# A change to a kernel

A Trainium2 kernel in raw Bass. Each change is traced through the code before it is run; then its result is given, and at the end why.

## The inputs

From the reference program:

~~~python
kernel_name = 'mk_macaron_d1_jaxref_r8_01b902'
~~~

The reference program's inputs, by name, type and shape:

~~~text
L0_attn_x: float32 [1, 1024, 256]
L0_attn_ln1_g: float32 [256]
L0_attn_ln1_b: float32 [256]
L0_attn_ln2_g: float32 [256]
L0_attn_ln2_b: float32 [256]
L0_attn_tm_g: float32 [256]
L0_attn_tm_b: float32 [256]
L0_attn_time_decay: float32 [256]
L0_attn_time_first: float32 [256]
L0_attn_Wk: float32 [256, 256]
L0_attn_Wv: float32 [256, 256]
L0_attn_Wr: float32 [256, 256]
L0_attn_Wo: float32 [256, 256]
L0_attn_bo: float32 [256]
L0_attn_cm_g: float32 [256]
L0_attn_cm_b: float32 [256]
L0_attn_Wck: float32 [256, 1024]
L0_attn_Wcv: float32 [1024, 256]
L0_attn_Wcr: float32 [256, 256]
L0_ffn_norm1_w: float32 [256]
L0_ffn_norm2_w: float32 [256]
L0_ffn_wq: float32 [256, 2048]
L0_ffn_wk: float32 [256, 512]
L0_ffn_wv: float32 [256, 512]
L0_ffn_wo: float32 [2048, 256]
L0_ffn_gate_w: float32 [256, 8]
L0_ffn_w1: float32 [8, 256, 512]
L0_ffn_w3: float32 [8, 256, 512]
L0_ffn_w2: float32 [8, 512, 256]
~~~

## The kernel

This version passes the check below. Parts that the changes do not touch are left out, as marked.

~~~python
from contextlib import ExitStack
import numpy as np
import concourse.bass as bass
from concourse import mybir
F32 = mybir.dt.float32
F32R = mybir.dt.float32r
BF16 = mybir.dt.bfloat16
F16 = mybir.dt.float16
I32 = mybir.dt.int32
U32 = mybir.dt.uint32
ALU = mybir.AluOpType
ACT = mybir.ActivationFunctionType
# ... lines 13 to 15 left out
NT, DC = T // P, D // P
HEADS, KVH, HD = 16, 4, 128
REP = HEADS // KVH
E, F = 8, 512
# ... lines 20 to 46 left out
def group_order(more, opening=False, carry=False):
# ... lines 48 to 50 left out
    blocks = [("kk", 1, DUE["q1"] - DUE["q1_each"])] if opening else []
    blocks += [("q1", k, DUE["q1"] + DUE["q1_each"] * k) for k in range(REP)]
# ... lines 53 to 65 left out
    if opening:
# ... lines 67 to 96 left out
    for n, (w, k, at) in enumerate(blocks):
        before = [(what, *blocks[n - 1][:2]) for what in ("project", "crossed", "straight", "rotated")] if n else [None] * 4
        two = [(what, *blocks[n - 2][:2]) for what in ("rotated",)] if n > 1 else [None]
        free = {"kk": None, "q1": None, "q0": ("scores", 3, REP - 1), "k": ("scores", NT - 1, REP - 1)}[w]
        add("PE", ("project", w, k), 1.39, at, before[0], free, ("w_split", 0, 0) if w in ("q0", "k") else None)
        add("ACT", ("crossed", w, k), 1.22, at, ("project", w, k), before[1], two[0])
        add("DVE", ("straight", w, k), 0.6, at, ("crossed", w, k), before[2])
        add("Pool", ("rotated", w, k), 5.34, at, ("crossed", w, k), ("straight", w, k), before[3])
        if (w, k) == ("q1", REP - 1) and more:
            add("Pool", ("w_split", 0, 0), 5.4, at + 0.1, ("project", w, k), ("rotated", w, k))
    if opening:
# ... lines 108 to 116 left out
    for step in steps:
        if step[0] == "scores" and step[1] == 4:
            later.append((step, ("rotated", "q1", step[2])))
        if step[:2] == ("scores", NT):
            later += [(step, ("rotated", "q0", hd)) for hd in range(REP)] + [(step, ("rotated", "k", 0))]
    for step, before in later:
        steps[step][3].append(before)
    leaves = {"scores": ["exp"], "project": ["straight"], "v": ["v_low"]}
    free_at = dict.fromkeys(("PE", "ACT", "DVE", "Pool"), 0.0)
    done, orders, slots = {}, {e: [] for e in free_at}, []
    while len(done) < len(steps):
        best = None
        for step, (engine, us, at, before) in steps.items():
# ... lines 130 to 132 left out
            if step[0] in leaves and len(slots) >= 2:
                user = slots[-2]
                left = [(what, *user[1:]) for what in leaves[user[0]]]
# ... lines 136 to 139 left out
            if best is None or rank < best[0]:
# ... lines 141 to 145 left out
        if step[0] in leaves:
            slots.append(step)
    return orders, max(done.values())
EARLY = 2
def scores_at(i):
    w = (i + 1) * P
    if w <= HALF:
        return 0, [(0, w)]
    if w - HALF > P:
        return 0, [(0, HALF), (HALF, w)]
    return HALF - w // 2, [(0, w // 2), (w // 2, w)]
DUE = {"q1": 0.52, "q1_each": 0.55, "q0": 12.79, "q0_each": -0.87, "scores": -0.1, "max": 3.51, "exp": -10.28,
       "turn": 0.18, "high": -18.47, "low": 9.71, "values": 14.03, "attn_high": 10.81, "attn_low": 8.77, "out": 2.86,
       "added": -8.89, "project": 0.44, "crossed": 3.72, "straight": -8.98, "rotated": -8.26}
SLACK = {"PE": 0.08, "ACT": 0.49, "DVE": 0, "Pool": 0.19}
def slot_users(order):
    found, n, last = {}, 0, [None, None]
    for step in order["PE"]:
        if step[0] in ("scores", "project") or step == ("v", NT - 1, 0):
            found[step] = (n % 2, last[n % 2])
            last[n % 2] = step
            n += 1
# ... lines 168 to 174 stand in the diff
    def rotate(n):
# ... lines 176 to 183 stand in the diff
        pe += [("scores", i, k) for i in range(EARLY)]
    pe += [("v", 4, 0), ("v", 5, 0)]
    for n in range(blocks):
        act += [("crossed", *_first[n])]
        act += [("qk_high", *_first[n - 1])] if 0 < n < blocks - 1 else []
        act += [("late_sqrt", 0, 0)] if n == 2 else []
        act += [("late_y", t, 0) for t in late] if n == 3 else []
# ... lines 191 to 197 stand in the diff
    dve += [("v_low", 0, 0), ("max", 0, 2), ("late_low", 0, 0), ("max", 1, 2), ("v_low", 1, 0)]
# ... lines 199 to 205 stand in the diff
C_SPARE = C_CHOICE + TOPK * NT
C_PLACE = C_SPARE + NS
C_LEFT = C_PLACE + P
C_TILE = C_LEFT + NT
C_ALL = C_TILE + 24
CHOICES = TOPK * NT
def constants():
    inv = (1.0 / THETA ** (np.arange(0, HD, 2, dtype=np.float32) / np.float32(HD))).astype(np.float32)
    ang = np.arange(T, dtype=np.float32)[None, :] * inv[:, None]
    cos, sin = np.cos(ang).astype(np.float32), np.sin(ang).astype(np.float32)
    rope = np.concatenate([np.concatenate([cos, cos]), np.concatenate([-sin, sin])], axis=1)
    ident = np.eye(P, dtype=np.float32)
    r = np.arange(P)
    mask = np.where(r[None, :] <= r[:, None], 0.0, -BIG).astype(np.float32)
    before = (r[:, None] < r[None, :]).astype(np.float32) / P
    small = np.zeros((P, C_ALL), np.float32)
    e = np.arange(E)
    small[:, C_KEY:C_KEY + E] = E - e
    small[:, C_THR:C_THR + E * E] = np.tile(np.where(e == 0, -1, e), E)
    small[:, C_BEFORE:C_BEFORE + E * E] = (e[None, :] < e[:, None]).ravel()
    small[:, C_SLOT:C_TOKEN] = np.repeat(np.arange(NS), E)
    small[:, C_TOKEN:C_CHOICE] = r[:, None] + P * np.arange(NT)
# ... lines 228 to 237 left out
def macaron(nc, a, out, scratch):
    rows_dram, sum_dram = scratch
    sums = [sum_dram, out.rearrange("a t d -> (a t) d")]
    with ExitStack() as ctx:
# ... lines 242 to 298 left out
            keysT = sb("keysT", [P, 2, T], F32R, c=phase)
# ... lines 300 to 317 left out
        with ExitStack() as phase:
# ... lines 319 to 333 left out
            first = sb("first", [P, E], c=phase)
# ... lines 335 to 367 left out
            cv_low = sb("cv_low", [P, IC, D], F32R, c=phase)
# ... lines 369 to 386 left out
        S = {}
        for name in (
            "square_in consts_in x_in x_read bd_ready onehot_ready ys_low x_sum x_ready stored scales_ready y_dve first_key rope_late x_in_last cols_in n1_in rope_in saved_late qkv_in wo_in saved base_in spare_in halved halves_in added ids_ready "
            "h_ready owner_ready dve_step consts_ready var_ready std_ready y_ready turned xT_ready "
            "w_split wo_split projected_qk v_done_ps wv_in wv_high wv_low cross_ready straight_ready rotated qk_ready v_high v_low "
# ... lines 392 to 400 left out
            "xT_done xT_high xT_low ck_done ck_relu ck_sq kT_high kT_ready cr_done cr_sig cv_done cv_used"
# ... lines 402 to 404 left out
        expert_in = [sem(f"expert_in_{e}") for e in range(E)]
        pair_in = [sem(f"pair_in_{n}") for n in range(NT // 2)]
        PAR = [(NS + 1) // 2, NS // 2]
        x_dram = a["L0_attn_x"].rearrange("a (t p) d -> p (a t) d", p=P)
        sum_tiles = [dst[0:T].rearrange("(t p) d -> p t d", p=P) for dst in sums]
        rows_tiles = rows_dram.rearrange("(t p) d -> p t d", p=P)
        wq_d = a["L0_ffn_wq"].rearrange("(c p) (g n) -> p c g n", p=P, g=KVH)
        wk_d = a["L0_ffn_wk"].rearrange("(c p) (g n) -> p c g n", p=P, g=KVH)
        wv_d = a["L0_ffn_wv"].rearrange("(c p) n -> p c n", p=P)
        wo_d = a["L0_ffn_wo"].rearrange("(g r p) d -> p g r d", p=P, g=KVH)
        def chunks(name):
            return a[name].rearrange("(c p) n -> p c n", p=P)
        def column(name):
            return a[name].rearrange("(c p) -> p c", p=P)
        def softmax_n(gg, i, hd):
            if gg % KVH == 0 and i < EARLY:
                return gg * SOFT + (hd * EARLY + i if hd < REP else EARLY * REP)
            return gg * SOFT + i * REP + hd
        ORDERS = {more: group_order(more, carry=True)[0] for more in (True, False)}
        SECOND = group_order(True, opening=True)[0]
        class Group:
# ... lines 426 to 432 stand in the diff
                    if step[0] == "project":
                        self.qk[step[1:]] = len(self.qk)
            def slot(self, step):
                return self.users[step][0]
            def v_bank(self, t):
                return V_BANK[t] if t < len(V_BANK) else 2 * self.slot(("v", t, 0))
            def terms(self, block):
                n = self.qk[block]
                if self.first:
                    return straight4[:, n % 4, :], crossed4[n % 4]
                r = self.qk0 - len(_first) * (self.gg // KVH + 1) + n
                return straight[:, r % 2, :], crossed[:, r % 2, :]
            def qk_n(self, block):
                return self.qk0 + self.qk[block]
        def out_bank(i, k, order):
            return 6 + (i + k) % 2 if i == NT - 1 and order is ORDERS[False] else 6 + i % 2
        def qk_place(what, k):
            if what in ("k", "kk"):
                return REP * HD, k, keysT[:, :, k * HALF:(k + 1) * HALF]
            half = int(what[1])
            return k * HD, half, queriesT[:, :, k, half * HALF:(half + 1) * HALF]
        block = ctx.enter_context(nc.Block())
        @block.sync
        def _(sp):
# ... lines 457 to 468 left out
            def attention_weights(f):
                def load(g, first=False):
                    gg = f * KVH + g
                    sp.dma_start(w_in[:, :, 0:REP * HD], wq_d[:, :, bass.ds(g, 1), :]).then_inc(S["qkv_in"], 16)
                    sp.dma_start(w_in[:, :, REP * HD:], wk_d[:, :, bass.ds(g, 1), :]).then_inc(S["qkv_in"], 16)
                    if first:
# ... lines 475 to 482 left out
                    if first:
# ... lines 484 to 499 left out
                for g in range(1, KVH):
                    sp.wait_ge(S["w_split"], 2 * (f * KVH + g))
# ... lines 502 to 555 left out
        def _(pool):
# ... lines 557 to 562 left out
            def group(f, g, order):
                grp = Group(f, g, order)
                for what, i, k in order["Pool"]:
                    if what == "wo_split":
                        continue
                    if what == "w_split":
                        pool.wait_ge(S["projected_qk"], grp.qk_n(("q1", REP - 1)) + 1)
                        split(grp.gg + 1, w_qkv, w_in[:], "qkv_in", 32, "w_split")
                        continue
                    _, half, dst = qk_place(i, k)
                    n, (direct, across) = grp.qk_n((i, k)), grp.terms((i, k))
                    pool.wait_ge(S["cross_ready"], n + 1)
                    r = n - len(_first) * (f + 1)
                    pool.tensor_tensor(across, across, rope[:, 1, half * HALF:(half + 1) * HALF], ALU.mult
                                       ).then_inc(S["rotated"], 1)
                    pool.wait_ge(S["rotated"], 3 * r + 1)
                    pool.wait_ge(S["straight_ready"], n + 1)
                    pool.tensor_tensor(dst[:, 0], direct, across, ALU.add).then_inc(S["rotated"], 1)
                    pool.wait_ge(S["rotated"], 3 * r + 2)
                    pool.tensor_tensor(direct, direct, across, ALU.add).then_inc(S["rotated"], 1)
                    pool.wait_ge(S["rotated"], 3 * r + 3)
                    pool.tensor_tensor(dst[:, 1], direct, dst[:, 0].bitcast(F32), ALU.subtract).then_inc(S["qk_ready"], 1)
                if order is SECOND or order is ORDERS[True]:
                    if g:
                        pool.wait_ge(S["out_ps"], 2 * NT * grp.gg)
                    else:
                        pool.wait_ge(S["v_done_ps"], NT * (f + 1))
                    split(grp.gg + 1, w_o[(grp.gg + 1) % 2], wo_in[:], "wo_in", 16, "wo_split")
# ... lines 591 to 608 left out
            def first_weights():
                pool.wait_ge(S["w_split"], 1)
                block = slice(0, REP * HD)
                pool.tensor_tensor(w_qkv[:, 1, :, block], w_in[:, :, block], w_qkv[:, 0, :, block].bitcast(F32), ALU.subtract
                                   ).then_inc(S["w_split"], 1)
            def attention(f):
# ... lines 615 to 619 left out
                pool.wait_ge(S["qk_ready"], 10 * KVH * f + len(_first))
# ... lines 621 to 623 left out
                group(f, 0, SECOND)
                for g in range(1, KVH - 1):
                    group(f, g, ORDERS[True])
                group(f, KVH - 1, ORDERS[False])
# ... lines 628 to 649 left out
                    if tau + 2 < NS:
                        gather(f, tau + 2)
                    if tau == 1:
                        pool.wait_ge(S["halves_in"], 16 * NT * (f + 1))
                    if tau:
                        scatter(f, tau - 1)
            attention(0)
            moe(0)
            attention(1)
            moe(1)
        @block.scalar
        def _(act):
            n_std = [0]
            def sqrt(k=1):
                n_std[0] += 1
                act.wait_ge(S["var_ready"], n_std[0])
                act.activation(std[:, 0:k, :], var[:, 0:k, :], ACT.Sqrt).then_inc(S["std_ready"], 1)
            def group(f, g, order):
                grp = Group(f, g, order)
                gg = grp.gg
                for what, i, k in order["ACT"]:
                    if what == "crossed":
# ... lines 672 to 684 stand in the diff
                                       ).then_inc(S["cross_ready"], 1)
# ... lines 686 to 691 stand in the diff
                        act.activation(half[:, 1:2], half[:, 0:1], ACT.Exp)
                    if what == "late_y":
                        take_y(f, i)
                    if what == "late_high":
                        token_high(f, 1, i)
                    if what == "v_high":
                        act.wait_ge(S["v_done_ps"], NT * f + i + 1)
                        act.activation(values[:, 0, i, :], ps[:, grp.v_bank(i), :], ACT.Copy).then_inc(S["v_high"], 1)
                    if what == "exp":
# ... lines 701 to 707 stand in the diff
                                       ps[:, 2 * slot_n:2 * slot_n + 2, :].rearrange("p b n -> p (b n)")[:, at:at + w], ACT.Exp,
                                       bias=negmax[:, m:m + 1], scale=-1.0, accum_out=rowsum[:, r:r + 1]).then_inc(S["exp_done"], 1)
                    if what == "high":
                        m = turns_before(i) + k
                        act.wait_ge(S["turn_done"], TURNS * gg + m + 1)
                        act.activation(probsT[:, m % 3, 0, :], ps[:, 4 + m % 2, :], ACT.Copy).then_inc(S["probsT_high"], 1)
                    if what == "attn_high":
                        act.wait_ge(S["pv_done"], NT * gg + i + 1)
                        act.activation(attnT[:, i % 2, 0, :], ps[:, 6 + i % 2, :], ACT.Copy).then_inc(S["attnT_high"], 1)
                    if what == "hT_out":
                        act.wait_ge(S["hT_done"], NT * f + i + 1)
                        act.activation(hT[:, i].rearrange("p c n -> p (c n)"), ps[:, i % 3, 0:D], ACT.Copy
                                       ).then_inc(S["hT_out"], 1)
            def first_weights(f):
                block = slice(0, REP * HD + HD * f)
                act.wait_ge(S["qkv_in"], 32 * (KVH * f + 1))
                act.activation(w_qkv[:, 0, :, block], w_in[:, :, block], ACT.Copy).then_inc(S["w_split"], 1)
            def first_key_weights():
                act.wait_ge(S["qkv_in"], 32)
                act.activation(w_qkv[:, 0, :, REP * HD:], w_in[:, :, REP * HD:], ACT.Copy).then_inc(S["first_key"], 1)
            def value_weights(f):
                act.wait_ge(S["wv_in"], 16 * (f + 1))
                act.activation(w_v[:, 0], wv_in[:], ACT.Copy).then_inc(S["wv_high"], 1)
            def stream_sqrt(half):
                n_std[0] += 1
                cols4 = slice(4 * half, 4 * half + 4)
                act.wait_ge(S["var_ready"], n_std[0])
                act.activation(std[:, :, cols4], var[:, :, cols4], ACT.Sqrt).then_inc(S["std_ready"], 1)
            def take_y(f, t):
                act.wait_ge(S["scales_ready"], 2 * f + t // 4 + 1)
                act.activation(y[:, t, :], x[:, t, :], ACT.Identity, scale=std[:, 0, t:t + 1], bias=std[:, 1, t:t + 1]
                               ).then_inc(S["y_ready"], 1)
            def token_high(f, half, c):
                act.wait_ge(S["n1_in"], 16)
                act.wait_ge(S["turned"], NT * f + 4 * half + 4)
                act.activation(tokT[:, 0, c, half * HALF:(half + 1) * HALF], ps[:, 2 * c + half, :], ACT.Copy,
                               scale=cols[:, c, N1:N1 + 1]).then_inc(S["tokT_high"], 1)
            def stream_start(f):
                for t in range(0 if f else Y_DVE, NT // 2):
                    take_y(f, t)
                if f == 0:
                    first_weights(f)
                for c in range(DC):
# ... lines 751 to 757 stand in the diff
                group(f, KVH - 1, ORDERS[False])
            def split_up(f, tau, k, e):
                par = tau % 2
                if tau >= 2:
                    act.wait_ge(S["up_done"], NS * f + tau - 1)
                block = slice(k * DC * F, (k + 1) * DC * F)
                act.activation(parts13[:, par, 0, block], experts[:, bass.ds(e, 1), block], ACT.Copy
                               ).then_inc(S["w13_high"], 1)
            def take_xs(f, tau):
                par = tau % 2
                if tau == 0:
                    act.wait_ge(S["cols_in"], 16 * 7)
                act.wait_ge(S["xs_turned"], NS * f + tau + 1)
                for c in range(DC):
                    act.activation(xsT[:, par, 0, c, :], ps[:, 4 + par, c * P:(c + 1) * P], ACT.Copy,
                                   scale=cols[:, c, N2:N2 + 1]).then_inc(S["xsT_high"], 1)
            def silu(f, tau):
                par = tau % 2
                act.wait_ge(S["up_done"], NS * f + tau + 1)
                act.activation(gated[:, par, :], ps[:, 2 * par, :], ACT.Silu).then_inc(S["silu_done"], 1)
            def take_hid(f, tau):
# ... lines 779 to 897 left out
            def squares(th):
                for ic in range(IC + 1):
# ... lines 900 to 905 left out
                    if ic:
                        n -= 1
                        act.wait_ge(S["ck_sq"], n + 1)
                        if th:
                            act.wait_ge(S["cv_done"], 4)
# ... lines 911 to 973 left out
        def _(dve):
            steps = [0]
            def link(ins):
                steps[0] += 1
                ins.then_inc(S["dve_step"], 1)
                dve.wait_ge(S["dve_step"], steps[0])
# ... lines 980 to 1016 left out
            def attention(f):
                if f == 0:
                    dve.wait_ge(S["x_in"], 16)
                    for t in range(NT // 2):
                        last = dve.bn_stats(stats[:, t, :], x[:, t, :])
                    link(last)
                    scales(0, stream_norms(0))
                    for t in range(Y_DVE):
                        dve.tensor_scalar(y[:, t, :], x[:, t, :], meanvar[:, t, 0:1], std[:, 0, t:t + 1],
                                          ALU.subtract, ALU.mult).then_inc(S["y_dve"], 1)
                    dve.wait_ge(S["first_key"], 1)
                    dve.tensor_tensor(w_qkv[:, 1, :, REP * HD:], w_in[:, :, REP * HD:], w_qkv[:, 0, :, REP * HD:].bitcast(F32),
                                      ALU.subtract).then_inc(S["first_key"], 1)
                    for t in range(NT // 2):
                        take_h(t)
                    for c in range(DC):
                        token_low(f, 0, c)
                    dve.wait_ge(S["x_in_last"], 16)
                    for t in range(NT // 2, NT):
                        last = dve.bn_stats(stats[:, t, :], x[:, t, :])
                    link(last)
                    value_weights(f)
# ... lines 1039 to 1045 stand in the diff
                group(f, 0, SECOND)
                if f == 0:
                    dve.wait_ge(S["consts_in"], 16 * 2)
                    dve.wait_ge(S["cols_in"], 16 * 7)
                    dve.tensor_copy(token_ids[:], small[:, C_TOKEN:C_CHOICE]).then_inc(S["ids_ready"], 1)
                    for c in range(DC):
                        dve.tensor_scalar(gate[:, c, :], gate[:, c, :], cols[:, c, N2:N2 + 1], None, ALU.mult
                                          ).then_inc(S["gate_ready"], 1)
                for g in range(1, KVH - 1):
                    group(f, g, ORDERS[True])
                group(f, KVH - 1, ORDERS[False])
                dve.wait_ge(S["out_added"], REP * NT * KVH * (f + 1))
            def group(f, g, order):
                grp = Group(f, g, order)
                gg = grp.gg
                for what, i, k in order["DVE"]:
                    if what == "straight":
# ... lines 1063 to 1069 stand in the diff
                                                 in1=rope[:, 0, half * HALF:(half + 1) * HALF],
                                                 op0=ALU.mult, op1=ALU.mult).then_inc(S["straight_ready"], 1)
                    if what == "times_sines":
                        n, (_, across) = grp.qk_n((i, k)), grp.terms((i, k))
                        dve.tensor_tensor(across, across, rope[:, 1, 0:HALF], ALU.mult).then_inc(S["sines_in"], 1)
                    if what == "qk_sum":
                        n, (direct, across) = grp.qk_n((i, k)), grp.terms((i, k))
                        dve.wait_ge(S["sines_in"], len(_first) * f + grp.qk[i, k] + 1)
                        dve.wait_ge(S["straight_ready"], n + 1)
                        dve.tensor_tensor(direct, direct, across, ALU.add).then_inc(S["qk_sum"], 1)
                    if what == "qk_low":
                        n, (direct, _), (_, _, dst) = grp.qk_n((i, k)), grp.terms((i, k)), qk_place(i, k)
# ... lines 1082 to 1087 stand in the diff
                        scales(1, late[0])
                    if what == "late_h":
                        take_h(i)
                    if what == "late_low":
                        token_low(f, 1, i)
                    if what == "v_low":
                        dve.wait_ge(S["v_high"], NT * f + i + 1)
                        dve.tensor_tensor(values[:, 1, i, :], ps[:, grp.v_bank(i), :], values[:, 0, i, :].bitcast(F32), ALU.subtract
                                          ).then_inc(S["v_low"], 1)
                    if what == "max":
                        s, w, m = 2 * grp.slot(("scores", i, k)), (i % NT + 1) * P, (i % 2) * REP + k
                        dve.wait_ge(S["scores_ready"], softmax_n(gg, i, k) + 1)
                        at, _ = scores_at(i % NT)
                        row = ps[:, s:s + 2, :].rearrange("p b n -> p (b n)")[:, at:at + w]
                        dve.tensor_tensor_reduce(out=row, in0=row, in1=causal[:, T - w:T], scale=-1.0, scalar=LARGEST,
                                                 op0=ALU.add, op1=ALU.min, accum_out=negmax[:, m:m + 1]
                                                 ).then_inc(S["max_ready"], 1)
                    if what == "low":
                        m = turns_before(i) + k
                        dve.wait_ge(S["probsT_high"], TURNS * gg + m + 1)
                        dve.tensor_tensor(probsT[:, m % 3, 1, :], ps[:, 4 + m % 2, :], probsT[:, m % 3, 0, :].bitcast(F32),
                                          ALU.subtract).then_inc(S["probsT_low"], 1)
                    if what == "attn_low":
                        m = (i % 4) * REP
                        dve.wait_ge(S["attnT_high"], NT * gg + i + 1)
# ... lines 1113 to 1115 left out
                    if what == "added":
                        m = (i % 4) * REP
                        dve.wait_ge(S["rowinv_ready"], NT * gg + i + 1)
                        dve.wait_ge(S["out_ps"], 2 * (NT * gg + i) + k + 1)
                        for hd in (2 * k, 2 * k + 1):
                            if hd:
                                dve.wait_ge(S["out_added"], REP * (NT * gg + i) + hd)
                            dve.scalar_tensor_tensor(out=h[:, i % NT, :], in0=ps[:, out_bank(i, k, order), (hd % 2) * D:(hd % 2 + 1) * D],
                                                     scalar=rowinv[:, m + hd:m + hd + 1], in1=h[:, i % NT, :],
                                                     op0=ALU.mult, op1=ALU.add).then_inc(S["out_added"], 1)
                        if k == 1 and order is ORDERS[False] and i >= 0:
                            dve.wait_ge(S["out_added"], REP * (NT * gg + i + 1))
# ... lines 1128 to 1130 left out
            def route(f):
# ... lines 1132 to 1159 left out
                link(dve.tensor_reduce(first[:], sq, AX.X, ALU.add))
                link(dve.tensor_tensor(work[:], ps[:, 1, 0:NT * E].rearrange("p (t e) -> p t e", t=NT),
                                       first[:].rearrange("p (o e) -> p o e", o=1).broadcast_to([P, NT, E]), ALU.add))
# ... lines 1163 to 1186 left out
                link(dve.tensor_tensor(tiles[:], tiles[:], first[:], ALU.add))
# ... lines 1188 to 1370 left out
            def gated_value(n):
                dve.wait_ge(S["cr_sig"], n + 1)
                dve.wait_ge(S["cv_done"], n + 1)
                link(dve.tensor_tensor(rg[:, n % 4, 0:D], rg[:, n % 4, 0:D], ps[:, 4 + n % 4, 0:D], ALU.mult))
                dve.tensor_tensor(x[:, n, :], x[:, n, :], rg[:, n % 4, 0:D], ALU.add).then_inc(S["cv_used"], 1)
                dve.wait_ge(S["cv_used"], n + 1)
                return dve.bn_stats(stats[:, n, :], x[:, n, :])
            def rwkv():
# ... lines 1379 to 1470 left out
                add_h(0)
                add_h(1)
                invert(LAST_NORM, 1, d1)
                shift(LAST_NORM, 1)
                gated_value(0)
                gated_value(1)
                low(1)
                gated_value(2)
                add_h(2)
                add_h(3)
                link(gated_value(3))
                squares(1)
                first_half = stream_norms(0)
                dve.wait_ge(S["w_split"], 2 * KVH + 1)
                dve.tensor_tensor(w_qkv[:, 1], w_in[:], w_qkv[:, 0].bitcast(F32), ALU.subtract).then_inc(S["w_split"], 1)
                scales(0, first_half)
                gated_value(4)
                for t in range(NT // 2):
                    take_h(t)
                gated_value(5)
                for c in range(DC):
# ... lines 1492 to 1498 stand in the diff
            attention(1)
            moe(1)
        @block.tensor
        def _(pe):
            def spin(n, bank=4):
                for _ in range(n):
                    pe.matmul(ps[:, bank, :], ones16[:], ones16x4, start=True, stop=True)
            def turn_tokens(f, t):
                if f == 0 and t < Y_DVE:
                    pe.wait_ge(S["y_dve"], t + 1)
                else:
                    pe.wait_ge(S["y_ready"], NT * f + t + 1 - Y_DVE)
                for c in range(DC):
                    last = pe.transpose(ps[:, 2 * c + t // 4, (t % 4) * P:(t % 4 + 1) * P], y[:, t, c * P:(c + 1) * P], ident)
                last.then_inc(S["turned"], 1)
            def attention(f):
                if f == 0:
                    pe.wait_ge(S["dve_step"], 1)
                    spin(OPENING_SPINS[0])
                    pe.wait_ge(S["square_in"], 16)
                    for t in range(NT // 2):
# ... lines 1520 to 1526 stand in the diff
                group(f, KVH - 1, ORDERS[False])
            def products(dst, lhsT, rhs, start, stop):
                pe.matmul(dst, lhsT[0], rhs[0], start=start, stop=False)
                pe.matmul(dst, lhsT[1], rhs[0], start=False, stop=False)
                return pe.matmul(dst, lhsT[0], rhs[1], start=False, stop=stop)
            def parts(tensor, *index):
                index += (slice(None),) * (len(tensor.shape) - 2 - len(index))
                return [tensor[(slice(None), part) + index] for part in range(2)]
            def group(f, g, order):
                grp = Group(f, g, order)
                gg = grp.gg
                every = slice(None)
                for step in order["PE"]:
# ... lines 1540 to 1547 stand in the diff
                        elif user is not None and user[0] == "v":
                            pe.wait_ge(S["v_low"], NT * f + user[1] + 1)
                        elif user is not None:
# ... lines 1551 to 1556 stand in the diff
                        if i == 0:
                            pe.wait_ge(S["wv_low"], f + 1)
                            if f:
                                pe.wait_ge(S["cv_used"], NT)
                        if i == 4:
                            pe.wait_ge(S["xT_ready"], NT * (f + 1))
                        if i == 6:
                            pe.wait_ge(S["v_low"], NT * f + 3)
                        for c in range(DC):
                            last = products(ps[:, grp.v_bank(i), :], parts(tokT, c, slice(i * P, (i + 1) * P)), parts(w_v, c),
# ... lines 1567 to 1585 stand in the diff
                            if g == 0:
                                pe.wait_ge(S["v_low"], NT * f + 6)
                        i %= NT
                        w = (i + 1) * P
                        q = parts(queriesT, k, slice(i * P, (i + 1) * P))
                        at, cuts = scores_at(i)
                        pair = ps[:, 2 * s:2 * s + 2, :].rearrange("p b n -> p (b n)")
                        for n, (lo, hi) in enumerate(cuts):
                            last = products(pair[:, at + lo:at + hi], q, parts(keysT, slice(lo, hi)), True, True)
                        last.then_inc(S["scores_ready"], 1)
                    if what == "turn":
                        m = turns_before(i) + k
                        if m < 2 and g == 0:
                            pe.wait_ge(S["v_low"], NT * f + m + 1)
                        if k == 0:
                            pe.wait_ge(S["exp_done"], softmax_n(gg, i, REP))
                        if m >= 2:
                            pe.wait_ge(S["probsT_low"], TURNS * gg + m - 1)
                        for hd in range(REP):
                            last = pe.transpose(ps[:, 4 + m % 2, hd * P:(hd + 1) * P],
                                                probs[:, i % 2, hd, k * P:(k + 1) * P], ident)
                        last.then_inc(S["turn_done"], 1)
                    if what == "values":
                        m = turns_before(i) + k
                        pe.wait_ge(S["probsT_low"], TURNS * gg + m + 1)
                        if g == 0 and k == i:
                            pe.wait_ge(S["v_low"], NT * f + (4, 7, 7, 7, 7, 7, 7, 8)[i])
                        if k == 0 and (g or i >= 2):
                            pe.wait_ge(S["out_added"], REP * (NT * gg + i - 1))
# ... lines 1615 to 1618 left out
                    if what == "hT":
                        if i == 0:
                            pe.wait_ge(S["exp_done"], softmax_n(gg, NT - 1, REP))
                        pe.wait_ge(S["out_added"], REP * (NT * gg + i + 1))
# ... lines 1623 to 1636 left out
                    if what == "out":
                        tail = i == NT - 1 and order is ORDERS[False]
                        if k == 0:
                            if i == 0:
                                pe.wait_ge(S["wo_split"], 2 * (gg + 1))
                            pe.wait_ge(S["attnT_low"], NT * gg + i + 1)
                        elif tail:
                            pe.wait_ge(S["out_added"], REP * (NT * gg + i))
                        else:
                            pe.wait_ge(S["out_added"], REP * (NT * gg + i) + 2)
                        for hd in (2 * k, 2 * k + 1):
                            last = products(ps[:, out_bank(i, k, order), (hd % 2) * D:(hd % 2 + 1) * D],
                                            [attnT[:, i % 2, part, hd * P:(hd + 1) * P] for part in range(2)],
                                            parts(w_o[(gg - (i < 0)) % 2], hd, every), True, True)
# ... lines 1651 to 1804 left out
            def value(n):
                pe.wait_ge(S["kT_ready"], IC * (n // 4 + 1))
                if n >= 4:
                    pe.wait_ge(S["cv_used"], n - 3)
                place = slice(n % 4 * P, (n % 4 + 1) * P)
                for ic in range(IC):
                    last = products(ps[:, 4 + n % 4, 0:D], [kT_high[:, ic, place], kT_low[:, ic, place]],
                                    [cv_high[:, ic], cv_low[:, ic]], ic == 0, ic == IC - 1)
                last.then_inc(S["cv_done"], 1)
            def rwkv():
# ... lines 1815 to 1835 left out
                for c in range(DC):
                    last = pe.matmul(ps[:, 3, 0:D], vmix[:, c:c + 1].broadcast_to([P, P]), Wo[:, c, :], start=(c == 0), stop=(c == DC - 1))
                last.then_inc(S["u_done"], 1)
                for n in range(1, NT // 2):
                    gates(n)
                spin(SPINS[4], 0)
                pe.wait_ge(S["r_ready"], 2)
                last_half(0)
                pe.wait_ge(S["wk_low"], 5)
                spin(SPINS[5], 0)
                squares_in(0)
                value(0)
                value(1)
                value(2)
                pe.wait_ge(S["cr_sig"], 4)
                last_half(1)
                value(3)
                squares_in(1)
                value(4)
                value(5)
                pe.wait_ge(S["cr_sig"], NT)
# ... lines 1857 to 1863 stand in the diff
            attention(1)
            moe(1)
_INS = ["L0_attn_x", "L0_attn_ln1_g", "L0_attn_ln1_b", "L0_attn_ln2_g", "L0_attn_ln2_b", "L0_attn_tm_g",
        "L0_attn_tm_b", "L0_attn_time_decay", "L0_attn_time_first", "L0_attn_Wv", "L0_attn_Wr", "L0_attn_Wo",
        "L0_attn_bo", "L0_attn_cm_g", "L0_attn_cm_b", "L0_attn_Wck", "L0_attn_Wcv", "L0_attn_Wcr",
        "L0_ffn_norm1_w", "L0_ffn_norm2_w", "L0_ffn_wq", "L0_ffn_wk", "L0_ffn_wv", "L0_ffn_wo",
        "L0_ffn_gate_w", "L0_ffn_w1", "L0_ffn_w3", "L0_ffn_w2"]
def kernel(**inputs):
    import concourse.bacc as _bacc
    from concourse.bass_utils import run_bass_kernel_spmd as _run
    nc = _bacc.Bacc("TRN2", target_bir_lowering=False, num_devices=1)
    arrays, args = {}, {}
    given = {name: inputs[name] for name in _INS}
    given.update(constants())
    for name, value in given.items():
        v = np.ascontiguousarray(value)
        arrays[f"in_{name}_dram"] = v
        args[name] = nc.dram_tensor(f"in_{name}_dram", v.shape, mybir.dt.from_np(v.dtype), kind="ExternalInput").ap()
    out = nc.dram_tensor("out_dram", (1, T + P, D), F32, kind="ExternalOutput").ap()
    scratch = (nc.dram_tensor("rows_dram", (T, D), F32, kind="Internal").ap(),
               nc.dram_tensor("sum_dram", (T + P, D), F32, kind="Internal").ap())
# ... lines 1885 to 1887 left out
~~~

## The check

Each version is built for the chip and then run in the instruction-level simulator with its race detector on. The run must end, and the outputs must be finite and agree with the reference within bounds. A version can fail by a data race, a semaphore race, a deadlock, NaN or inf, wrong values, a read of memory that it has not written, or a refusal by the build. The simulator fills memory that was never written with NaN and refuses most reads of bytes that still belong to an earlier tile. The race detector takes semaphore waits and drains, with what follows from them, as order. Queue order serves between TensorE's matmuls and transposes, except in the row-tile case below; on another engine it does not order a compute instruction's write after an earlier compute instruction's read, whatever the distance. It also counts as data races, when nothing orders them, two engines on one PSUM bank and 32-partition quadrant, reads included; two matmuls from different row tiles of one tiling mode into one bank and quadrant; and two Pool instructions in which different Q7 cores both read or both write the same 16 partitions, the cores being counted from each operand's start partition. A wait on an engine's compute instruction covers its earlier compute instructions. Most reads of SBUF or PSUM bytes last written under another tensor's name are refused, padding included.

## Change 1, to the kernel above

~~~diff
--- before.py
+++ after.py
@@ -168,7 +168,7 @@
     return found, last
 _first = [("k", 0)] + [("q0", k) for k in range(REP)]
 V_BANK = [4, 5, 7, 6, 1, 3, 7]
-def opening():
+def opening(f):
     pe, act, dve, pool = [], [], [], []
     blocks, early = len(_first), len(_first) + REP
     late = range(NT // 2, NT)
@@ -176,8 +176,9 @@
         return [(step, *_first[n]) for step in ("straight", "times_sines", "qk_sum")]
     def lows(*which):
         return [("qk_low", *_first[n]) for n in which]
+    between = [[], [("cv", NT - 1, 0)], [], [("v", 0, 0)], [("v", 1, 0)]] if f else [[], [("v", 0, 0)], [("v", 1, 0)], [], []]
     for n in range(blocks):
-        pe += [("project", *_first[n])] + ([("v", n - 1, 0)] if n in (1, 2) else [])
+        pe += [("project", *_first[n])] + between[n]
     pe += [("spin", 6, 5), ("scores", 0, 0)] + [("late_turn", t, 0) for t in late] + [("v", 2, 0), ("scores", 1, 0)]
     for k in range(1, REP):
         pe += [("spin", 6, 4)] if k < REP - 1 else [("v", 3, 0)]
@@ -191,7 +192,7 @@
     act += [("qk_high", *_first[3]), ("exp", 0, 0), ("qk_high", *_first[4]), ("exp", 1, 0), ("v_high", 0, 0)]
     act += [("exp", 0, 1), ("late_high", 0, 0), ("exp", 1, 1), ("v_high", 1, 0), ("late_high", 1, 0)]
     act += [("exp", i, k) for k in range(2, REP) for i in range(EARLY)] + [("v_high", 2, 0), ("v_high", 3, 0)]
-    dve += rotate(0) + rotate(1) + lows(0) + [("late_norms", 0, 0)]
+    dve += rotate(0) + rotate(1) + lows(0) + ([("cv", NT - 1, 0)] if f else []) + [("late_norms", 0, 0)]
     dve += rotate(2) + lows(1) + [("late_scales", 0, 0)]
     dve += rotate(3) + lows(2) + [("late_h", NT // 2, 0), ("max", 0, 0)]
     dve += rotate(4) + [("max", 1, 0)] + lows(3) + [("max", 0, 1), ("max", 1, 1)] + lows(4)
@@ -199,7 +200,7 @@
     dve += [("max", 0, 3), ("late_low", 1, 0), ("max", 1, 3), ("v_low", 2, 0), ("v_low", 3, 0)]
     dve += [("late_h", t, 0) for t in late[1:]]
     return {"PE": pe, "ACT": act, "DVE": dve, "Pool": pool}
-FIRST = opening()
+FIRST = [opening(f) for f in range(2)]
 C_KEY, C_THR, C_BEFORE, C_SLOT = 0, 8, 72, 136
 C_TOKEN = C_SLOT + NS * E
 C_CHOICE = C_TOKEN + NT
@@ -426,7 +427,7 @@
             def __init__(self, f, g, order):
                 self.gg = f * KVH + g
                 self.users, self.last = slot_users(order)
-                self.first = first = order is FIRST
+                self.first = first = order in FIRST
                 self.qk0 = 10 * KVH * f + (0 if first else len(_first) + 10 * g + (1 if g else 0))
                 self.qk = {}
                 for step in order["PE"]:
@@ -672,13 +673,13 @@
                         n, (_, across), s = grp.qk_n((i, k)), grp.terms((i, k)), grp.slot(("project", i, k))
                         scale = SCALE if i in ("k", "kk") else 1.0
                         act.wait_ge(S["projected_qk"], n + 1)
-                        if order is FIRST and grp.qk[i, k] >= 4:
+                        if order in FIRST and grp.qk[i, k] >= 4:
                             act.wait_ge(S["qk_sum"], len(_first) * f + grp.qk[i, k] - 3)
-                        elif order is FIRST and grp.qk[i, k] == 3 and f:
+                        elif order in FIRST and grp.qk[i, k] == 3 and f:
                             act.wait_ge(S["saved"], 16)
                         elif order is SECOND and grp.qk[i, k] == 0:
                             act.wait_ge(S["qk_ready"], n)
-                        elif order is not FIRST:
+                        elif order not in FIRST:
                             act.wait_ge(S["qk_ready"], n - 1)
                         act.activation(across[0:64, :], ps[64:128, 2 * s, :], ACT.Copy, scale=scale)
                         act.activation(across[64:128, :], ps[0:64, 2 * s, :], ACT.Copy, scale=scale
@@ -686,6 +687,8 @@
                     if what == "qk_high":
                         (direct, _), (_, _, dst) = grp.terms((i, k)), qk_place(i, k)
                         act.wait_ge(S["qk_sum"], len(_first) * f + grp.qk[i, k] + 1)
+                        if f and i == "k":
+                            act.wait_ge(S["cv_done"], NT)
                         act.activation(dst[:, 0], direct, ACT.Copy).then_inc(S["qk_high"], 1)
                     if what == "late_sqrt":
                         stream_sqrt(1)
@@ -701,7 +704,7 @@
                         n, w, slot_n = softmax_n(gg, i, k), (i % NT + 1) * P, grp.slot(("scores", i, k))
                         m, r = (i % 2) * REP + k, (i % 4) * REP + k
                         at, _ = scores_at(i % NT)
-                        if order is FIRST and f:
+                        if order in FIRST and f:
                             act.wait_ge(S["saved_late"], 16)
                         act.wait_ge(S["max_ready"], n + 1)
                         act.activation(probs[:, i % 2, k, 0:w],
@@ -751,7 +754,7 @@
                     token_high(f, 0, c)
                 value_weights(f)
             def attention(f):
-                group(f, 0, FIRST)
+                group(f, 0, FIRST[f])
                 group(f, 0, SECOND)
                 for g in range(1, KVH - 1):
                     group(f, g, ORDERS[True])
@@ -1039,7 +1042,7 @@
                     dve.wait_ge(S["square_in"], 16)
                     link(dve.tensor_copy(causal[:, T - P:T], square[:, 1, :]))
                     dve.wait_ge(S["rope_in"], 16)
-                group(f, 0, FIRST)
+                group(f, 0, FIRST[f])
                 if f == 0:
                     dve.tensor_copy(square16[:], square[:]).then_inc(S["consts_ready"], 1)
                     dve.wait_ge(S["rope_late"], 16)
@@ -1063,7 +1066,7 @@
                         n, (direct, _), s = grp.qk_n((i, k)), grp.terms((i, k)), grp.slot(("project", i, k))
                         _, half, _ = qk_place(i, k)
                         dve.wait_ge(S["cross_ready"], n + 1)
-                        if order is FIRST and grp.qk[i, k] >= 4:
+                        if order in FIRST and grp.qk[i, k] >= 4:
                             dve.wait_ge(S["qk_ready"], n - 3)
                         dve.scalar_tensor_tensor(out=direct, in0=ps[:, 2 * s, :],
                                                  scalar=SCALE if i in ("k", "kk") else 1.0,
@@ -1082,6 +1085,8 @@
                         dve.wait_ge(S["qk_high"], len(_first) * f + grp.qk[i, k] + 1)
                         dve.tensor_tensor(dst[:, 1], direct, dst[:, 0].bitcast(F32), ALU.subtract
                                           ).then_inc(S["qk_ready"], 1)
+                    if what == "cv":
+                        link(gated_value(i))
                     if what == "late_norms":
                         late[0] = stream_norms(1)
                     if what == "late_scales":
@@ -1492,7 +1497,6 @@
                     token_low(1, 0, c)
                 value_weights(1)
                 gated_value(6)
-                link(gated_value(7))
             attention(0)
             moe(0)
             rwkv()
@@ -1520,7 +1524,7 @@
                         turn_tokens(f, t)
                     spin(OPENING_SPINS[1])
                 pe.wait_ge(S["xT_ready"], NT * f + 4)
-                group(f, 0, FIRST)
+                group(f, 0, FIRST[f])
                 group(f, 0, SECOND)
                 for g in range(1, KVH - 1):
                     group(f, g, ORDERS[True])
@@ -1540,8 +1544,8 @@
                     what, i, k = step
                     if step in grp.users:
                         (s, user), of = grp.users[step], grp
-                        if user is None and order is not FIRST:
-                            of = Group(f, 0, FIRST) if g == 0 else Group(f, g - 1, SECOND if g == 1 else ORDERS[True])
+                        if user is None and order not in FIRST:
+                            of = Group(f, 0, FIRST[f]) if g == 0 else Group(f, g - 1, SECOND if g == 1 else ORDERS[True])
                             user = of.last[s]
                         if user is not None and user[0] == "scores":
                             pe.wait_ge(S["exp_done"], softmax_n(of.gg, user[1], user[2]) + 1)
@@ -1551,6 +1555,8 @@
                             pe.wait_ge(S["straight_ready"], of.qk_n(user[1:]) + 1)
                     if what == "spin":
                         spin(k, i)
+                    if what == "cv":
+                        value(i)
                     if what == "late_turn":
                         turn_tokens(f, i)
                     if what == "v":
@@ -1567,19 +1573,19 @@
                                             c == 0, c == DC - 1)
                         last.then_inc(S["v_done_ps"], 1)
                     if what == "project":
-                        if order is FIRST and i == "k" and f == 0:
+                        if order in FIRST and i == "k" and f == 0:
                             pe.wait_ge(S["first_key"], 2)
                         else:
-                            pe.wait_ge(S["w_split"], 2 * (gg + (1 if i in ("q1", "kk") or order is FIRST else 2)))
+                            pe.wait_ge(S["w_split"], 2 * (gg + (1 if i in ("q1", "kk") or order in FIRST else 2)))
                         col, half, _ = qk_place(i, k)
                         for c in range(DC):
                             last = products(ps[:, 2 * s, :], parts(w_qkv, c, slice(col, col + HD)),
                                             parts(tokT, c, slice(half * HALF, (half + 1) * HALF)), c == 0, c == DC - 1)
                         last.then_inc(S["projected_qk"], 1)
                     if what == "scores":
-                        if order is FIRST and i == 0:
+                        if order in FIRST and i == 0:
                             pe.wait_ge(S["qk_ready"], 10 * gg + k + 2)
-                        elif i % NT == 0 and k == 0 and order is not FIRST:
+                        elif i % NT == 0 and k == 0 and order not in FIRST:
                             pe.wait_ge(S["qk_ready"], 10 * (gg + i // NT) + 5)
                         if i == 4:
                             pe.wait_ge(S["qk_ready"], 10 * gg + 6 + k + 1)
@@ -1857,7 +1863,6 @@
                 for t in range(NT // 2):
                     turn_tokens(1, t)
                 value(6)
-                value(7)
             attention(0)
             moe(0)
             rwkv()
~~~

### Trace

1. The diff, in order:
 - `opening(f)`: for f=1, PE order gains `("cv", 7, 0)` after block 1, and v0, v1 move after blocks 3 and 4. f=0 keeps v0, v1 after blocks 1 and 2.
 - DVE order for f=1 gains `("cv", 7, 0)` after `lows(0)`.
 - `FIRST` becomes a list of two orders, and `is FIRST` becomes `in FIRST`.
 - ACT `qk_high`: for f=1 and block "k", a wait on `cv_done` of 8 before the write to `keysT`.
 - DVE handler: `link(gated_value(i))`. PE handler: `value(i)`, bank 7.
 - Removed: `value(7)` and `link(gated_value(7))` at the end of rwkv.
 - Calls use `FIRST[f]`.

2. Selection by `in`. Can a dict test equal to the wrong entry? List membership falls back to dict equality. SECOND and both ORDERS are other programs, with scores of tile 4 and later and a Pool list of rotations, so they match neither FIRST order. `Group(f, 0, FIRST[f])` for the previous slot user picks the same f. For f=0, `between` is `[[], v0, v1, [], []]`, identical to the old `n in (1, 2)`. The first attention keeps its instruction stream.

3. Slots for f=1. `slot_users` counts scores, project and ("v", 7, 0). The step ("cv", 7, 0) has another name and is not counted. Projects take slots 0,1,0,1,0, banks 0,2,0,2,0, and scores(0,0) takes slot 1, as before. `self.qk` still runs 0 to 4.

4. PE `value(7)`. It waits `kT_ready >= IC*2` and `cv_used >= 4`, then writes `ps[:, 7, 0:D]`. The bank's earlier reader is gated_value(3), whose increment makes `cv_used` 4, so the wait closes that reuse. `start` is true at ic=0, so the accumulation starts afresh. Projects 0 and 1 wrote banks 0 and 2 and cannot disturb bank 7's written-bits.

5. Who touches bank 7 or the other gated banks next? v0 (bank 4) waits `cv_used >= NT`, which is 8. v1 uses bank 5, the spin uses bank 6 and v2 bank 7, all later on PE. The wait at v0 therefore covers gated_value(4) to (7). Project 2, project 3 and v0 come between the cv and anything on bank 7. ACT's `crossed` reads banks 0 and 2 in this stretch. No PSUM conflict arises.

6. Does moving the DVE half create a cycle? DVE runs straight 0, sines, sum, the same for 1, low 0, cv.
 - low 0 needs qk_high 0 on ACT, which comes after crossed 0 and crossed 1.
 - qk_high 0 needs `qk_sum >= 6` and `cv_done >= 8`.
 - `cv_done` 8 comes from PE after project 1, both slots having their previous users settled, and needs only `cv_used` 4 and `kT_ready`, reached in rwkv.
 
 PE project 2 waits for straight 0 and project 3 for straight 1, both ahead of the cv on DVE. v0 waits for cv_used 8, produced after low 0. No member waits on v0. ACT crossed 3 waits `saved`. Even if the store behind it waited on gated 7, qk_high 0 sits before crossed 3 on ACT, so DVE can pass.

7. The later stretch: late_norms follows the cv and `link` waits for bn_stats of row 7, so `stats` is complete. late_sqrt on ACT is at n=2, after qk_high 1, and needs late_norms only. crossed 4 needs qk_sum of block 1, already issued. max(0,0) on DVE comes before rotate(4). scores(0,0) on PE follows project 4, which needs only straight 2, and v1. Its own slot 1 needs straight 3 and `qk_ready >= 10*4+2 = 42`, which is low 1. All precede max(0,0). No cycle.

8. Semaphore counts. `cv_done` still goes 1 to 8 from PE alone and `cv_used` 1 to 8 from DVE alone. gated_value(7) waits `cr_sig >= 8`, and PE already waited for `cr_sig` NT in rwkv. `dve_step` gets the same two increments, one for the inner link and one for the outer, and `steps[0]` is counted at emission, so each wait keeps its own target. No different increments can meet a wait.

9. Memory that now overlaps in time. value(7) reads `kT_high`, `kT_low`, `cv_high`, `cv_low`, while attention tensors `keysT` and `cv_low` are both allocated with `c=phase`, in separate phases, and so may share bytes. Does something write the attention tensors before value(7)? The first write of `keysT` is qk_high 0, now after `cv_done >= 8`. A wait on PE's instruction covers its reads. qk_high 1 to 4, exp and v_high follow that wait on the ACT queue, and low 0 follows qk_high 0. Closed for keys, queries and values.

10. Left before that wait: crossed 0 and 1, and straight, times_sines and qk_sum 0 and 1, into `crossed4` and `straight4`. Formerly value(7) preceded project 0 on PE, so `projected_qk` ordered it before these writes. Whether those buffers share bytes with kT or cv is in allocation lines left out. Nothing printed shows such a share. The `saved` wait marks only the fourth crossed buffer as reusing something stored.

11. gated_value(7) reads `rg[:, 3, 0:D]` and updates `x[:, 7, :]`. qk_high 0 and 1 used to be ordered after it through `qk_sum`, and now are not: qk_high 1 waits qk_sum 7, which precedes the cv. A fault would need `rg` to lie under `keysT` or the first block of `queriesT`, and those addresses are left out too. For `x`, exp waits `saved_late` before `probs`. crossed 0 and 1 were never ordered with gated 7, since `xT_ready` comes before it, so rg lying under those would have raced already. The Pool's late work waits `qk_ready` 45, which is after all five lows and hence after the cv.

12. Values. v0 and v1 read `tokT` first half and `w_v`, unchanged. v_high waits `v_done_ps` 9 and 10, still in order. x row 7 is finished before norms, take_y and the late turns. All operands are legal: VectorE reads one PSUM input.

13. Weighing: waits, banks and counts all close. The riskiest access is value(7)'s read of kT/cv beside the new attention writes, closed for `keysT` by `act.wait_ge(S["cv_done"], NT)`. What stays open is hidden placement of `straight4`, `crossed4` and `rg`; a data race or stale-name read would be the first failure there. The forecast is a pass.

Verdict before the run: it passes the check (chance of passing: 69 in 100).

### Result

The version passed the check. It also gave the right result on a Trainium2 chip.

## Why change 1 passed

A near version failed with a data race:

~~~text
RaceCondition: Single-core race (core 0)
WRITE(keysT) without proper synchronization with prior op READ(cv_low) which is PE instruction #3501, but this WRITE is only synchronized with PE instructions through #3498.
Prior Instruction I-14646 :  PE Matmult out=[dt.float32@ps_set+3584:[[4096, 128], [1, 256]]] in=[dt.float32r@cv_low_set:[[2048, 128], [1, 256]], dt.float32r@kT_high_set+384:[[4096, 128], [1, 128]]] start_tensor_calc=False stop_tensor_calc=False tile_size=(128, 128) tile_position=(0, 0) 
[cut]
~~~

From that version to this one:

~~~diff
--- before.py
+++ after.py
@@ -688,4 +688,6 @@
                         (direct, _), (_, _, dst) = grp.terms((i, k)), qk_place(i, k)
                         act.wait_ge(S["qk_sum"], len(_first) * f + grp.qk[i, k] + 1)
+                        if f and i == "k":
+                            act.wait_ge(S["cv_done"], NT)
                         act.activation(dst[:, 0], direct, ACT.Copy).then_inc(S["qk_high"], 1)
                     if what == "late_sqrt":
~~~

The risk is moving `value(7)` from the end of `rwkv()` into the f = 1 attention order. Its matmuls read `kT_high`, `kT_low`, `cv_high` and `cv_low`. The ACT `qk_high` step meanwhile starts writing `keysT`, and the message shows that this write meets a read of `cv_low`.

`qk_high` for block "k" waits `qk_sum >= 6`. That chain goes back only to projections before the `cv` step on PE, so it does not cover `value(7)`. The added `act.wait_ge(S["cv_done"], NT)` does, because the eighth `cv_done` increment sits on the last matmul of `value(7)`. Later ACT writes follow on that queue, and `qk_low` waits for `qk_high`.

The near version lacks just this wait. Its message names WRITE(keysT) against READ(cv_low) by PE #3501, synchronized only through #3498. Output offset 3584 is bank 7 (3584 / 512), and `kT_high_set+384` is place 3 of 128 columns, which together fit `value(7)`. #3501 is then likely its third matmul, and #3498 the last one of projection 1.

The deciding rule is the checker's, shown by the message: a write to bytes that another engine reads needs a wait that covers the read. The wait in the code supplies it.

The trace in hindsight. The forecast was right. Step 9 decided it: it asked what writes attention tensors before `value(7)` has read, and closed that with the `cv_done` wait, the line the near version lacks.

Step 7 is false in "crossed 4 needs qk_sum of block 1": the wait is 5 + 4 - 3 = 6, which is block 0's sum. The absence of a cycle still holds.

Steps 10 and 11 rested on left-out allocations of `crossed4`, `straight4` and `rg`. The passing run settles those doubts for the checker. The message confirms step 9's supposition that `keysT` and `cv_low` share bytes.

To carry over. When a step that reads one phase's tensors is moved past the start of the next phase, find the first write to each tensor that may reuse those bytes and check that its waits reach the moved step's last read, not merely earlier instructions on the same engine.
